# A change to a kernel

A Trainium2 kernel in raw Bass. Each change is traced through the code before it is run; then its result is given, and at the end why.

## The inputs

From the reference program:

~~~python
kernel_name = 'mk_adaln_d1_jaxref_r8_3aa023'
~~~

The reference program's inputs, by name, type and shape:

~~~text
L0_attn_x: float32 [4, 1024, 256]
L0_attn_Wk: float32 [256, 256]
L0_attn_bk: float32 [256]
L0_attn_Wv: float32 [256, 256]
L0_attn_bv: float32 [256]
L0_attn_Wr: float32 [256, 256]
L0_attn_br: float32 [256]
L0_attn_Wo: float32 [256, 256]
L0_attn_bo: float32 [256]
L0_attn_tmk: float32 [1, 1, 256]
L0_attn_tmv: float32 [1, 1, 256]
L0_attn_tmr: float32 [1, 1, 256]
L0_attn_time_decay: float32 [256]
L0_attn_time_first: float32 [256]
L0_ffn_gate_w: float32 [8, 256]
L0_ffn_Wg: float32 [8, 256, 64]
L0_ffn_Wu: float32 [8, 256, 64]
L0_ffn_Wd: float32 [8, 64, 256]
L0_ffn_sWg: float32 [256, 128]
L0_ffn_sWu: float32 [256, 128]
L0_ffn_sWd: float32 [128, 256]
L0_c: float32 [4, 256]
L0_wmod: float32 [256, 1536]
~~~

## The kernel

This version passes the check below. Parts that the changes do not touch are left out, as marked.

~~~python
from collections import namedtuple
from contextlib import ExitStack
import concourse.bass as bass
from concourse import mybir
ALU = mybir.AluOpType
ACT = mybir.ActivationFunctionType
AX = mybir.AxisListType
F32 = mybir.dt.float32
F32R = mybir.dt.float32r
P = 128
B, T, H = 4, 1024, 256
KH = H // P
CH = 512
TT = CH // P
NC = B * T // CH
E, M = 8, 64
NP = E * M // P
NB = NP + 1
EPS = 1e-5
START = -1e30
K, V, R, O = range(4)
EXP_SET = "natural_log_exp_and_others"
SILU_SET = "silu_and_others"
Chunk = namedtuple("Chunk", "n batch half")
def chunk(n):
    return Chunk(n, n // 2, n % 2)
def chunk_in_loop(i, offset):
    return Chunk(2 * i + offset, i + offset // 2, offset % 2)
def adaln_rwkv_moe(nc, x, Wk, bk, Wv, bv, Wr, br, Wo, bo, tmk, tmv, tmr, time_decay, time_first,
                   gate_w, Wg, Wu, Wd, sWg, sWu, sWd, cond, wmod, out):
    x_chunks = x.rearrange("b (g t p) h -> (b g) p t h", t=TT, p=P)
    out_chunks = out.rearrange("b (g t p) h -> (b g) p t h", t=TT, p=P)
    with ExitStack() as ctx:
        def sb(name, shape, dt=F32):
            return ctx.enter_context(nc.sbuf_tensor(name, shape, dt))
        def sem(name):
            return ctx.enter_context(nc.semaphore(name))
        ident = sb("ident", [P, P])
        ones_r = sb("ones_r", [P, P], F32R)
# ... lines 40 to 42 left out
        rows = sb("rows", [24, P])
        cols = sb("cols", [P, 24])
        condT = sb("condT", [P, 2 * B])
        decay = sb("decay", [P, KH])
        modc = sb("modc", [P, 4, KH, B])
        gb = sb("gb", [P, B, H])
        bo_b = sb("bo_b", [P, H])
# ... lines 50 to 52 left out
        bias_r = sb("bias_r", [P, B, H], F32R)
        WT = sb("WT", [P, 4, KH, H])
        WoG = sb("WoG", [P, B, KH, H])
# ... lines 56 to 62 left out
        x_in = [sb(f"x_in{h}", [P, TT, H]) for h in range(2)]
# ... lines 64 to 68 left out
        ev = sb("ev", [P, KH, CH])
# ... lines 70 to 80 left out
        wmod_sb = pool_x[:, :].rearrange("p (k q) -> p k q", k=KH)
        x1 = [pool_x[:, h * TT * H:(h + 1) * TT * H].rearrange("p (t h) -> p t h", t=TT) for h in range(2)]
# ... lines 83 to 89 left out
        ga = pool_a[:, NB * H:NB * H + B * H].rearrange("p (b h) -> p b h", b=B)
# ... lines 91 to 95 left out
        mm = [ctx.enter_context(nc.psum_tensor(f"mm{i}", [P, CH], F32)) for i in range(4)]
        yo = [ctx.enter_context(nc.psum_tensor(f"yo{i}", [P, CH], F32)) for i in range(2)]
        tp = ctx.enter_context(nc.psum_tensor("tp", [P, CH], F32))
        cb = ctx.enter_context(nc.psum_tensor("cb", [P, CH], F32))
# ... lines 100 to 115 left out
                self.h_done = sem(f"{name}_h_done")
        norm1, norm2 = Norm("n1"), Norm("n2")
        gabo = ga
        gmag = norm2.xn[:, :, :].rearrange("p (b g) h -> p b g h", b=2)
        rows_in, cond_in, sq_in, up_in, dn_in, bo_in, gw_in = (
            sem(n) for n in ("rows_in", "cond_in", "sq_in", "up_in", "dn_in", "bo_in", "gw_in"))
        consts_done, ident_done, sel_done = sem("consts_done"), sem("ident_done"), sem("sel_done")
        init_done = sem("init_done")
        cols_turned, cols_done, cond_done, decay_done, rest_done = (
            sem(n) for n in ("cols_turned", "cols_done", "cond_done", "decay_done", "rest_done"))
        modc_mm, modc_done, gates_mm, gates_step, gates_done = (
            sem(n) for n in ("modc_mm", "modc_done", "gates_mm", "gates_step", "gates_done"))
        bias_step, bias_done = sem("bias_step"), sem("bias_done")
        w_turned, wt_done, wog_done, gwt_done = (
            sem(n) for n in ("w_turned", "wt_done", "wog_done", "gwt_done"))
        up_hi_done, up_lo_done, wdg_done = sem("up_hi_done"), sem("up_lo_done"), sem("wdg_done")
# ... lines 132 to 136 left out
        kvr_done = sem("kvr_done")
# ... lines 138 to 175 left out
        ROUTE_STEPS = 19
        block = ctx.enter_context(nc.Block())
        def wait(eng, s, value):
            if not (isinstance(value, int) and value <= 0):
                eng.wait_ge(s, value)
        @block.sync
        def _(sp):
            def load(c, first=False):
                if not first:
                    wait(sp, x1_done, 2 * (c.n - 1))
                sp.dma_start(x_in[c.half][:, :, :], x_chunks[c.n]).then_inc(x_loaded[c.half], 16)
            def store(c):
                wait(sp, x2_done, 2 * (c.n + 1))
                sp.dma_start(out_chunks[c.n], x1[c.half][:, :, :]).then_inc(stored[c.half], 16)
            load(chunk(0), first=True)
            for h in range(2):
                sp.sem_inc(stored[h], 16)
            for kc in range(KH):
                sp.dma_start(wmod_sb[:, kc, :], wmod[kc * P:(kc + 1) * P, :]).then_inc(cond_in, 16)
            load(chunk(1), first=True)
            sp.dma_start(bo_b[:, :], bo.rearrange("(a h) -> a h", a=1).to_broadcast([P, H])
                         ).then_inc(bo_in, 16)
            for kc in range(KH):
                sp.dma_start(w_up[:, kc, 0, P:].rearrange("p (e m) -> p e m", m=M),
                             Wg[:, kc * P:(kc + 1) * P, :].rearrange("e p m -> p e m")).then_inc(up_in, 16)
                sp.dma_start(w_up[:, kc, 0, 0:P], sWg[kc * P:(kc + 1) * P, :]).then_inc(up_in, 16)
            sp.dma_start(w_dn[:, 1:, :], Wd.rearrange("(i e) m h -> (e m) i h", e=2)).then_inc(dn_in, 16)
            sp.dma_start(w_dn[:, 0, :], sWd).then_inc(dn_in, 16)
            load(chunk(2))
            with sp.Fori(0, 2) as i:
# ... lines 206 to 211 left out
            for h in range(2):
                sp.wait_ge(stored[h], 16 * (NC // 2 + 1))
        @block.gpsimd
        def _(pool):
            nc.gpsimd.memset(ident[:, :], 0.0).then_inc(consts_done, 1)
            nc.gpsimd.memset(sel_f[:, :, :], 0.0).then_inc(consts_done, 1)
            nc.gpsimd.memset(small[:, 0, :], EPS).then_inc(consts_done, 1)
            nc.gpsimd.memset(small[:, 1, :], -0.5).then_inc(consts_done, 1)
            nc.gpsimd.memset(small[:, 2, :], 0.0).then_inc(consts_done, 1)
            pool.wait_ge(consts_done, 5)
            nc.gpsimd.affine_select(out=ident[:, :], in_=ident[:, :], compare_op=ALU.not_equal, fill=1.0,
                                    base=0, pattern=[[-1, P]], channel_multiplier=1).then_inc(ident_done, 1)
            for part in range(2):
                pool.wait_ge(sel_done, part) if part else None
                nc.gpsimd.affine_select(
                    out=sel_f[:, :, :].rearrange("p i (e m) -> p i e m", m=M),
                    in_=sel_f[:, :, :].rearrange("p i (e m) -> p i e m", m=M),
                    compare_op=ALU.not_equal, fill=1.0, base=-E * part,
                    pattern=[[-2, NP], [-1, 2], [0, M]], channel_multiplier=1).then_inc(sel_done, 1)
            def rstd(norm, c):
                wait(pool, norm.mv_done, TT * (c.n + 1))
                wait(pool, norm.xn_done, TT * c.n)
                nc.gpsimd.tensor_tensor(norm.ve[:, :], norm.mv[:, :, 1], small[:, 0, :], ALU.add
                                        ).then_inc(norm.pool_step, 1)
                pool.wait_ge(norm.pool_step, 3 * c.n + 1)
                nc.gpsimd.tensor_tensor(norm.rstd[:, :], norm.ve[:, :], small[:, 1, :], ALU.pow
                                        ).then_inc(norm.pool_step, 1)
                pool.wait_ge(norm.pool_step, 3 * c.n + 2)
                nc.gpsimd.tensor_tensor(norm.mr[:, :], norm.mv[:, :, 0], norm.rstd[:, :], ALU.mult
                                        ).then_inc(norm.pool_step, 1)
                pool.wait_ge(norm.pool_step, 3 * c.n + 3)
                nc.gpsimd.tensor_tensor(norm.shift[:, :], small[:, 2, :], norm.mr[:, :], ALU.subtract
                                        ).then_inc(norm.rstd_done, 1)
            rstd(norm1, chunk(0))
            pool.wait_ge(up_hi_done, 4)
            for kc in range(KH):
                for gu in range(2):
                    nc.gpsimd.tensor_tensor(w_up_l[:, kc, gu, :], w_up[:, kc, gu, :],
                                            w_up_h[:, kc, gu, :].bitcast(F32), ALU.subtract
                                            ).then_inc(up_lo_done, 1)
            rstd(norm1, chunk(1))
            pool.wait_ge(dn_in, 32)
            pool.wait_ge(gates_step, 8 * B)
            for b in range(B):
                for e in range(NB):
                    nc.gpsimd.tensor_tensor(WdG[:, b, e, :], w_dn[:, e, :], gb[:, b, :], ALU.mult
                                            ).then_inc(wdg_done, 1)
            rstd(norm2, chunk(0))
            with pool.Fori(0, 3) as i:
                for offset in (1, 2):
                    rstd(norm1, chunk_in_loop(i, offset + 1))
# ... lines 263 to 265 left out
        def _(ac):
            def normalise(norm, src, c, pick_mod=True):
                wait(ac, norm.rstd_done, c.n + 1)
                wait(ac, norm.turned, KH * c.n)
                for t in range(TT):
                    nc.scalar.activation(norm.xn[:, t, :], src[:, t, :], ACT.Identity,
                                         bias=norm.shift[:, t:t + 1], scale=norm.rstd[:, t:t + 1]
                                         ).then_inc(norm.xn_done, 1)
                if pick_mod:
                    pick(norm, c)
            def pick(norm, c):
                if c.half == 0:
                    mod, first, done = (mod1, 0, mod1_done) if norm is norm1 else (mod2, 2, mod2_done)
                    nc.scalar.activation(mod[:, :, :], modc[:, first:first + 2, :, bass.ds(c.batch, 1)]
                                         .rearrange("p q k b -> p q (k b)"), ACT.Identity).then_inc(done, 1)
            def affine1(c, kc):
                ac.wait_ge(norm1.turned, KH * c.n + kc + 1)
                wait(ac, mixed_done, 3 * KH * c.n)
                ac.wait_ge(mod1_done, c.batch + 1)
                scale, shift = mod1[:, 1, kc:kc + 1], mod1[:, 0, kc:kc + 1]
                last = nc.scalar.activation(hT[c.half][:, kc, 1:CH + 1], tp[:, :], ACT.Identity,
                                            bias=shift, scale=scale)
                if c.half == 0:
                    last = nc.scalar.activation(hT[1][:, kc, 0:1], tp[:, CH - 1:CH], ACT.Identity,
                                                bias=shift, scale=scale)
                last.then_inc(norm1.h_done, 1)
            def affine2(c, kc):
                src = (tp, cb)[kc]
                ac.wait_ge(mod2_done, c.batch + 1)
                ac.wait_ge(norm2.turned, KH * c.n + kc + 1)
                scale, shift = mod2[:, 1, kc:kc + 1], mod2[:, 0, kc:kc + 1]
                nc.scalar.activation(h2_h[:, kc, :], src[:, :], ACT.Identity, bias=shift, scale=scale)
                nc.scalar.activation(h2[:, kc, :], src[:, :], ACT.Identity, bias=shift, scale=scale
                                     ).then_inc(norm2.h_done, 1)
            def add_bias(c, j):
                w, kc = divmod(j, KH)
                ac.wait_ge(kvr_mm, 3 * KH * c.n + j + 1)
                nc.scalar.activation(kvr[:, w, kc, :], mm[j % 4][:, :], ACT.Identity,
                                     bias=bias_cols[w][:, kc:kc + 1]).then_inc(kvr_done, 1)
            def part_mix(c, w):
                if w == 0:
                    wait(ac, kvr_mm, 3 * KH * c.n)
                for kc in range(KH):
                    if w == 0:
                        ac.wait_ge(norm1.h_done, KH * c.n + kc + 1)
                    nc.scalar.activation(mixed[:, w, kc, :], hT[c.half][:, kc, 0:CH], ACT.Identity,
                                         scale=rest[:, KH * w + kc:KH * w + kc + 1]).then_inc(part_mixed, 1)
            def state_exponentials(c):
                for n, j in enumerate((1, 0)):
                    ac.wait_ge(arg_done, 5 * c.n + 2 + n)
                    nc.scalar.activation(arg[:, j, :, :], arg[:, j, :, :], ACT.Exp).then_inc(exp_done, 1)
# ... lines 317 to 330 left out
            def tanh_r(c):
                ac.wait_ge(kvr_done, 3 * KH * (c.n + 1))
                nc.scalar.activation(sgm, sgm, ACT.Tanh, scale=0.5).then_inc(sgm_done, 1)
# ... lines 334 to 336 left out
            def project_and_scan(c, cur=None):
                add_bias(c, 0)
                add_bias(c, 1)
                if cur:
                    affine2(cur, 0)
                add_bias(c, 2)
                add_bias(c, 3)
                state_exponentials(c)
                if cur:
                    affine2(cur, 1)
                output_exponentials(c)
                add_bias(c, 4)
                add_bias(c, 5)
                if cur:
                    gap_exponential(cur)
                reciprocal_seed(c)
            def gap_exponential(c):
                ac.wait_ge(gap_done, c.n + 1)
                nc.scalar.activation(r1[:, 3, :], r1[:, 2, :], ACT.Exp).then_inc(gap_exp, 1)
# ... lines 356 to 382 left out
                    affine2(cur, 0)
                    affine2(cur, 1)
                    gap_exponential(cur)
            for r0, src in ((0, cond), (8, tmk), (10, tmv), (12, tmr), (14, bk), (16, bv), (18, br),
                            (20, time_decay), (22, time_first)):
                n = src.shape[0]
                ac.dma_start(rows[r0:r0 + n, :], src).then_inc(rows_in, 16)
            for w, src in enumerate((Wk, Wv, Wr, Wo)):
                ac.dma_start(w_nat[:, w, :, :], src.rearrange("(a p) h -> p a h", p=P)).then_inc(sq_in, 16)
            ac.dma_start(gw[:, :], gate_w).then_inc(gw_in, 16)
            for kc in range(KH):
                ac.dma_start(w_up[:, kc, 1, P:].rearrange("p (e m) -> p e m", m=M),
                             Wu[:, kc * P:(kc + 1) * P, :].rearrange("e p m -> p e m")).then_inc(up_in, 16)
                ac.dma_start(w_up[:, kc, 1, 0:P], sWu[kc * P:(kc + 1) * P, :]).then_inc(up_in, 16)
            nc.scalar.preload_act_table_set(SILU_SET)
            ac.wait_ge(cols_done, 1)
            nc.scalar.activation(condT[:, :], cols[:, 0:2 * B], ACT.Silu).then_inc(cond_done, 1)
            nc.scalar.preload_act_table_set(EXP_SET)
            nc.scalar.activation(decay[:, :], col["td"], ACT.Exp).then_inc(decay_done, 1)
            normalise(norm1, x_in[0], chunk(0), pick_mod=False)
            ac.wait_ge(modc_done, 4)
            pick(norm1, chunk(0))
            for kc in range(KH):
                affine1(chunk(0), kc)
            ac.wait_ge(rest_done, 1)
            for w in range(3):
                part_mix(chunk(0), w)
            for w in range(4):
                ac.wait_ge(w_turned, w + 1)
                nc.scalar.activation(WT[:, w, :, :], mm[w][:, :].rearrange("p (k h) -> p k h", k=KH),
                                     ACT.Identity, scale=-0.5 if w == O else 1.0).then_inc(wt_done, 1)
            ac.wait_ge(w_turned, 5)
            for dst in (gw_hl[:, :, 0:E], gwT[:, :, :]):
                nc.scalar.activation(dst, cb[:, 0:KH * E].rearrange("p (k e) -> p k e", k=KH),
                                     ACT.Identity).then_inc(gwt_done, 1)
            project_and_scan(chunk(0))
            ac.wait_ge(up_in, 8 * 16)
            for kc in range(KH):
                for gu in range(2):
                    nc.scalar.activation(w_up_h[:, kc, gu, :], w_up[:, kc, gu, :], ACT.Identity
                                         ).then_inc(up_hi_done, 1)
            step(None, chunk(0), chunk(1))
            with ac.Fori(0, 3) as i:
                for offset in (1, 2):
                    step(*(chunk_in_loop(i, offset + d) for d in (-1, 0, 1)))
# ... lines 428 to 434 left out
        def _(pe):
            def turn(norm, c, kc, dst):
                for t in range(TT):
                    last = nc.tensor.transpose(dst[:, t * P:(t + 1) * P], norm.xn[:, t, kc * P:(kc + 1) * P],
                                               ident[:, :])
                last.then_inc(norm.turned, 1)
            def turn1(c, kc, first=False):
                if kc == 0:
                    pe.wait_ge(norm1.xn_done, TT * (c.n + 1))
                    if not first:
                        pe.wait_ge(route_step, ROUTE_STEPS * (c.n - 2) + 1)
                else:
                    pe.wait_ge(norm1.h_done, KH * c.n + 1)
                turn(norm1, c, kc, tp)
# ... lines 449 to 452 left out
            def project(c, parts, first=False):
                for j in parts:
                    w, oc = divmod(j, KH)
                    if oc == 0:
                        pe.wait_ge(mixed_done, 3 * KH * c.n + KH * (w + 1))
                    if j >= 4:
                        pe.wait_ge(kvr_done, 3 * KH * c.n + j - 3)
                    elif not first:
                        if j % 2 == 0:
                            pe.wait_ge(silu_done, NB * (c.n - 2) + 4 + j // 2)
                        else:
                            pe.wait_ge(prod_done, NB * (c.n - 2) + 4 + j // 2)
                    for kc in range(KH):
                        last = nc.tensor.matmul(mm[j % 4][:, :], WT[:, w, kc, oc * P:(oc + 1) * P],
                                                mixed[:, w, kc, :], start=(kc == 0), stop=(kc == KH - 1))
                    last.then_inc(kvr_mm, 1)
            def output(c, tiles):
                pe.wait_ge(rw_done, c.n + 1)
                for t in tiles:
                    dst = yo[t // 2][:, (t % 2) * H:(t % 2 + 1) * H]
                    nc.tensor.matmul(dst, ones_r[:, :], bias_r[:, c.batch, :], start=True, stop=False)
                    for kc in range(KH):
                        last = nc.tensor.matmul(dst, rw[:, kc, t * P:(t + 1) * P], WoG[:, c.batch, kc, :],
                                                start=False, stop=(kc == KH - 1))
                last.then_inc(wo_mm, 1)
# ... lines 478 to 529 left out
            def step(prev, cur, nxt):
# ... lines 531 to 549 left out
                if prev:
                    up(prev, 8)
                    up(prev, 9)
                    if nxt:
                        pe.wait_ge(norm1.h_done, KH * (nxt.n + 1))
                    spread_comb(prev, 4)
                if nxt:
# ... lines 557 to 563 left out
                logits(cur)
                for t in range(1, TT):
                    down(prev, t)
            pe.wait_ge(ident_done, 1)
            pe.wait_ge(rows_in, 9 * 16)
            nc.tensor.transpose(mm[0][:, 0:24], rows[:, :], ident[0:24, 0:24]).then_inc(cols_turned, 1)
            pe.wait_ge(cond_done, 1)
            pe.wait_ge(cond_in, 2 * 16)
            for n, q in enumerate((0, 1, 3, 4)):
                for oc in range(KH):
                    for kc in range(KH):
                        at = (n * KH + oc) * B
                        last = nc.tensor.matmul(
                            mm[1][:, at:at + B], wmod_sb[:, kc, q * H + oc * P:q * H + (oc + 1) * P],
                            condT[:, :].rearrange("p (b k) -> p k b", k=KH)[:, kc, :],
                            start=(kc == 0), stop=(kc == KH - 1))
            last.then_inc(modc_mm, 1)
            pe.wait_ge(norm1.xn_done, TT)
            turn(norm1, chunk(0), 0, tp)
            pe.wait_ge(norm1.h_done, 1)
            turn(norm1, chunk(0), 1, tp)
            pe.wait_ge(sq_in, 4 * 16)
            pe.wait_ge(modc_done, 4)
            for w in range(4):
                for kc in range(KH):
                    for oc in range(KH):
                        last = nc.tensor.transpose(mm[w][:, kc * H + oc * P:kc * H + (oc + 1) * P],
                                                   w_nat[:, w, oc, kc * P:(kc + 1) * P], ident[:, :])
                last.then_inc(w_turned, 1)
            pe.wait_ge(gw_in, 16)
            for kc in range(KH):
                last = nc.tensor.transpose(cb[:, kc * E:(kc + 1) * E], gw[:, kc * P:(kc + 1) * P],
                                           ident[0:E, 0:E])
            last.then_inc(w_turned, 1)
            pe.wait_ge(wt_done, 4)
            pe.wait_ge(init_done, 1)
            project(chunk(0), range(6), first=True)
            for b in range(B):
                if b >= 2:
                    pe.wait_ge(gates_step, 8 * (b - 1))
                for g, q in enumerate((2, 5)):
                    for kc in range(KH):
                        last = nc.tensor.matmul(
                            yo[b % 2][:, g * H:(g + 1) * H],
                            condT[:, 2 * b + kc:2 * b + kc + 1].to_broadcast([P, P]),
                            wmod_sb[:, kc, q * H:(q + 1) * H], start=(kc == 0), stop=(kc == KH - 1))
                last.then_inc(gates_mm, 1)
            turn1(chunk(1), 0, first=True)
            turn1(chunk(1), 1)
            pe.wait_ge(bias_done, 2)
            pe.wait_ge(wog_done, B)
            output(chunk(0), (0, 1))
            output(chunk(0), (2, 3))
            pe.wait_ge(kvr_done, 3 * KH)
            project(chunk(1), range(4), first=True)
            turn2(chunk(0))
            project(chunk(1), range(4, 6))
            pe.wait_ge(gwt_done, 3)
# ... lines 622 to 638 left out
        def _(ve):
# ... lines 640 to 648 left out
            def stats1(c):
                stats(norm1, x_in[c.half], c, (x_loaded[c.half], 16 * (c.batch + 1)))
            def mix(c, w):
                for kc in range(KH):
                    ve.wait_ge(part_mixed, 3 * KH * c.n + KH * w + kc + 1)
                    nc.vector.scalar_tensor_tensor(
                        out=mixed[:, w, kc, :], in0=hT[c.half][:, kc, 1:CH + 1],
                        scalar=mix_cols[w][:, kc:kc + 1], in1=mixed[:, w, kc, :],
                        op0=ALU.mult, op1=ALU.add).then_inc(mixed_done, 1)
# ... lines 658 to 748 left out
            def route(c, n):
# ... lines 750 to 752 left out
                V = nc.vector
# ... lines 754 to 863 left out
            for e in range(E):
                nc.vector.memset(prio[:, :, e], float(E - e))
            nc.vector.memset(hT[0][:, :, 0:1], 0.0)
            nc.vector.memset(gmag[:, 0, 0, 0:P], 1.0).then_inc(bias_step, 1)
            nc.vector.memset(bias_r[:, :, :].bitcast(F32), 0.0).then_inc(bias_step, 1)
            ve.wait_ge(bias_step, 2)
            nc.vector.tensor_copy(ones_r[:, :], gmag[:, 0, 0, 0:P]).then_inc(bias_step, 1)
            ve.wait_ge(sel_done, 2)
            nc.vector.tensor_copy(sel[:, :, :], sel_f[:, :, :]).then_inc(init_done, 1)
            ve.wait_ge(cols_turned, 1)
            nc.vector.tensor_copy(cols[:, :], mm[0][:, 0:24]).then_inc(cols_done, 1)
            ve.wait_ge(cols_done, 1)
            nc.vector.tensor_scalar(rest[:, :], cols[:, 2 * B:2 * B + 3 * KH], -1.0, 1.0, ALU.mult, ALU.add
                                    ).then_inc(rest_done, 1)
            stats1(chunk(0))
            ve.wait_ge(modc_mm, 1)
            for n in range(4):
                nc.vector.tensor_scalar(modc[:, n, :, :],
                                        mm[1][:, n * KH * B:(n + 1) * KH * B].rearrange("p (k b) -> p k b", b=B),
                                        float(n % 2), None, ALU.add).then_inc(modc_done, 1)
            ve.wait_ge(decay_done, 1)
            nc.vector.tensor_scalar(decay[:, :], decay[:, :], -1.0, None, ALU.mult).then_inc(decay_done, 1)
            for w in range(3):
                mix(chunk(0), w)
            ve.wait_ge(decay_done, 2)
            scan_max(chunk(0))
            scan_bb(chunk(0))
            scan_aa(chunk(0))
            for n in range(5):
                out_sums(chunk(0), n)
            stats1(chunk(1))
            ve.wait_ge(bias_step, 3)
            for b in range(B):
                ve.wait_ge(gates_mm, b + 1)
                raw = yo[b % 2][:, :].rearrange("p (g h) -> p g h", g=2)
                for g, dst in enumerate((ga, gb)):
                    nc.vector.tensor_scalar(dst[:, b, :], raw[:, g, :], 0.0, 2.0, ALU.is_ge, ALU.mult
                                            ).then_inc(gates_step, 1)
                for g, dst in enumerate((ga, gb)):
                    ve.wait_ge(gates_step, 8 * b + g + 1)
                    nc.vector.scalar_tensor_tensor(out=gmag[:, b % 2, g, :], in0=dst[:, b, :], scalar=1.0,
                                                   in1=raw[:, g, :], op0=ALU.subtract, op1=ALU.mult
                                                   ).then_inc(gates_step, 1)
                for g in range(2):
                    ve.wait_ge(gates_step, 8 * b + g + 3)
                    nc.vector.tensor_scalar(gmag[:, b % 2, g, :], gmag[:, b % 2, g, :], 0.25, None, ALU.max
                                            ).then_inc(gates_step, 1)
                for g, dst in enumerate((ga, gb)):
                    ve.wait_ge(gates_step, 8 * b + g + 5)
                    nc.vector.scalar_tensor_tensor(out=dst[:, b, :], in0=dst[:, b, :], scalar=1.0,
                                                   in1=gmag[:, b % 2, g, :], op0=ALU.subtract, op1=ALU.mult
                                                   ).then_inc(gates_step, 1)
            ve.wait_ge(gates_step, 8 * B)
            ve.wait_ge(bo_in, 16)
            ve.wait_ge(wt_done, 4)
            for b in range(B):
                nc.vector.tensor_tensor(WoG[:, b, :, :], WT[:, O, :, :],
                                        ga[:, b, :].unsqueeze(1).to_broadcast([P, KH, H]), ALU.mult
                                        ).then_inc(wog_done, 1)
            ve.wait_ge(wog_done, B)
            nc.vector.tensor_tensor(gabo[:, :, :], ga[:, :, :], bo_b[:, :].unsqueeze(1).to_broadcast([P, B, H]),
                                    ALU.mult).then_inc(gates_done, 1)
            ve.wait_ge(gates_done, 1)
            nc.vector.tensor_copy(bias_r[0:1, :, :], gabo[0:1, :, :]).then_inc(bias_done, 1)
            nc.vector.tensor_copy(bias_r[32:33, :, :], gabo[32:33, :, :]).then_inc(bias_step, 1)
            ve.wait_ge(bias_step, 4)
            nc.vector.tensor_tensor(bias_r[32:33, :, :], gabo[32:33, :, :], bias_r[32:33, :, :].bitcast(F32),
                                    ALU.subtract).then_inc(bias_done, 1)
            for n in range(4):
                divide(chunk(0), n)
            mix(chunk(1), 0)
            mix(chunk(1), 1)
            ve.wait_ge(gwt_done, 2)
            nc.vector.tensor_tensor(gw_hl[:, :, E:2 * E], gwT[:, :, :], gw_hl[:, :, 0:E].bitcast(F32),
                                    ALU.subtract).then_inc(gwt_done, 1)
            residual1(chunk(0), 0)
            residual1(chunk(0), 1)
# ... lines 941 to 960 left out
                    weigh(last, e)
            for k in range(2):
                residual2(last, k)
_INS = ['L0_attn_x', 'L0_attn_Wk', 'L0_attn_bk', 'L0_attn_Wv', 'L0_attn_bv', 'L0_attn_Wr', 'L0_attn_br',
        'L0_attn_Wo', 'L0_attn_bo', 'L0_attn_tmk', 'L0_attn_tmv', 'L0_attn_tmr', 'L0_attn_time_decay',
        'L0_attn_time_first', 'L0_ffn_gate_w', 'L0_ffn_Wg', 'L0_ffn_Wu', 'L0_ffn_Wd', 'L0_ffn_sWg',
        'L0_ffn_sWu', 'L0_ffn_sWd', 'L0_c', 'L0_wmod']
_ROWS = {'L0_attn_bk', 'L0_attn_bv', 'L0_attn_br', 'L0_attn_tmk', 'L0_attn_tmv', 'L0_attn_tmr',
         'L0_attn_time_decay', 'L0_attn_time_first', 'L0_c'}
def kernel(**inputs):
    import numpy as _np
    import concourse.bacc as _bacc
    from concourse import mybir as _mybir
    from concourse.bass_utils import run_bass_kernel_spmd as _run
    nc = _bacc.Bacc("TRN2", target_bir_lowering=False, num_devices=1)
    arrays, args = {}, []
    for name in _INS:
        a = _np.ascontiguousarray(inputs[name])
        if name in _ROWS:
            a = a.reshape(-1, P)
        arrays[f"in_{name}_dram"] = a
        args.append(nc.dram_tensor(f"in_{name}_dram", a.shape, _mybir.dt.from_np(a.dtype), kind="ExternalInput").ap())
    out = nc.dram_tensor("out_0_dram", (B, T, H), F32, kind="ExternalOutput").ap()
# ... lines 984 to 987 left out
~~~

## The check

Each version is built for the chip and then run in the instruction-level simulator with its race detector on. The run must end, and the outputs must be finite and agree with the reference within bounds. A version can fail by a data race, a semaphore race, a deadlock, NaN or inf, wrong values, a read of memory that it has not written, or a refusal by the build. The simulator fills memory that was never written with NaN and refuses most reads of bytes that still belong to an earlier tile.

## Change 1, to the kernel above

~~~diff
--- before.py
+++ after.py
@@ -26,8 +26,7 @@
     return Chunk(n, n // 2, n % 2)
 def chunk_in_loop(i, offset):
     return Chunk(2 * i + offset, i + offset // 2, offset % 2)
-def adaln_rwkv_moe(nc, x, Wk, bk, Wv, bv, Wr, br, Wo, bo, tmk, tmv, tmr, time_decay, time_first,
-                   gate_w, Wg, Wu, Wd, sWg, sWu, sWd, cond, wmod, out):
+def adaln_rwkv_moe(nc, x, vectors, Wk, Wv, Wr, Wo, bo, gate_w, Wg, Wu, Wd, sWg, sWu, sWd, wmod, out):
     x_chunks = x.rearrange("b (g t p) h -> (b g) p t h", t=TT, p=P)
     out_chunks = out.rearrange("b (g t p) h -> (b g) p t h", t=TT, p=P)
     with ExitStack() as ctx:
@@ -116,16 +115,19 @@
                 self.h_done = sem(f"{name}_h_done")
         norm1, norm2 = Norm("n1"), Norm("n2")
         gabo = ga
-        gmag = norm2.xn[:, :, :].rearrange("p (b g) h -> p b g h", b=2)
+        gate_rows = norm2.xn[0:B, 0:2, :]
+        gate_size = norm2.xn[0:B, 2:4, :]
+        pick_row = ev[0:B, 0, :].rearrange("p (b n) -> p b n", n=P)
         rows_in, cond_in, sq_in, up_in, dn_in, bo_in, gw_in = (
             sem(n) for n in ("rows_in", "cond_in", "sq_in", "up_in", "dn_in", "bo_in", "gw_in"))
         consts_done, ident_done, sel_done = sem("consts_done"), sem("ident_done"), sem("sel_done")
         init_done = sem("init_done")
         cols_turned, cols_done, cond_done, decay_done, rest_done = (
             sem(n) for n in ("cols_turned", "cols_done", "cond_done", "decay_done", "rest_done"))
-        modc_mm, modc_done, gates_mm, gates_step, gates_done = (
-            sem(n) for n in ("modc_mm", "modc_done", "gates_mm", "gates_step", "gates_done"))
-        bias_step, bias_done = sem("bias_step"), sem("bias_done")
+        modc_mm, modc_done, gates_mm, gates_step, gates_spread, gates_done = (
+            sem(n) for n in ("modc_mm", "modc_done", "gates_mm", "gates_step", "gates_spread", "gates_done"))
+        ones_step, bias_cleared, gabo_done, bias_round, bias_done = (
+            sem(n) for n in ("ones_step", "bias_cleared", "gabo_done", "bias_round", "bias_done"))
         w_turned, wt_done, wog_done, gwt_done = (
             sem(n) for n in ("w_turned", "wt_done", "wog_done", "gwt_done"))
         up_hi_done, up_lo_done, wdg_done = sem("up_hi_done"), sem("up_lo_done"), sem("wdg_done")
@@ -190,8 +192,8 @@
             load(chunk(0), first=True)
             for h in range(2):
                 sp.sem_inc(stored[h], 16)
-            for kc in range(KH):
-                sp.dma_start(wmod_sb[:, kc, :], wmod[kc * P:(kc + 1) * P, :]).then_inc(cond_in, 16)
+            for q in (slice(0, 2 * H), slice(2 * H, 6 * H)):
+                sp.dma_start(wmod_sb[:, :, q], wmod[:, q].rearrange("(k p) q -> p k q", p=P)).then_inc(cond_in, 16)
             load(chunk(1), first=True)
             sp.dma_start(bo_b[:, :], bo.rearrange("(a h) -> a h", a=1).to_broadcast([P, H])
                          ).then_inc(bo_in, 16)
@@ -218,9 +220,13 @@
             nc.gpsimd.memset(small[:, 0, :], EPS).then_inc(consts_done, 1)
             nc.gpsimd.memset(small[:, 1, :], -0.5).then_inc(consts_done, 1)
             nc.gpsimd.memset(small[:, 2, :], 0.0).then_inc(consts_done, 1)
-            pool.wait_ge(consts_done, 5)
+            nc.gpsimd.memset(pick_row[:, :, :], 0.0).then_inc(consts_done, 1)
+            pool.wait_ge(consts_done, 6)
             nc.gpsimd.affine_select(out=ident[:, :], in_=ident[:, :], compare_op=ALU.not_equal, fill=1.0,
                                     base=0, pattern=[[-1, P]], channel_multiplier=1).then_inc(ident_done, 1)
+            nc.gpsimd.affine_select(out=pick_row[:, :, :], in_=pick_row[:, :, :], compare_op=ALU.not_equal,
+                                    fill=1.0, base=0, pattern=[[-1, B], [0, P]], channel_multiplier=1
+                                    ).then_inc(ident_done, 1)
             for part in range(2):
                 pool.wait_ge(sel_done, part) if part else None
                 nc.gpsimd.affine_select(
@@ -243,20 +249,33 @@
                 nc.gpsimd.tensor_tensor(norm.shift[:, :], small[:, 2, :], norm.mr[:, :], ALU.subtract
                                         ).then_inc(norm.rstd_done, 1)
             rstd(norm1, chunk(0))
+            pool.wait_ge(gates_done, 2 * B)
+            pool.wait_ge(wt_done, 4)
+            for b in range(B):
+                nc.gpsimd.tensor_tensor(WoG[:, b, :, :], WT[:, O, :, :],
+                                        ga[:, b, :].unsqueeze(1).to_broadcast([P, KH, H]), ALU.mult
+                                        ).then_inc(wog_done, 1)
+            pool.wait_ge(bo_in, 16)
+            pool.wait_ge(wog_done, B)
+            nc.gpsimd.tensor_tensor(gabo[0:33, :, :], ga[0:33, :, :],
+                                    bo_b[0:33, :].unsqueeze(1).to_broadcast([33, B, H]), ALU.mult
+                                    ).then_inc(gabo_done, 1)
+            rstd(norm1, chunk(1))
+            pool.wait_ge(bias_round, 2)
+            nc.gpsimd.tensor_tensor(bias_r[32:33, :, :], gabo[32:33, :, :], bias_r[32:33, :, :].bitcast(F32),
+                                    ALU.subtract).then_inc(bias_done, 1)
             pool.wait_ge(up_hi_done, 4)
             for kc in range(KH):
                 for gu in range(2):
                     nc.gpsimd.tensor_tensor(w_up_l[:, kc, gu, :], w_up[:, kc, gu, :],
                                             w_up_h[:, kc, gu, :].bitcast(F32), ALU.subtract
                                             ).then_inc(up_lo_done, 1)
-            rstd(norm1, chunk(1))
+            rstd(norm2, chunk(0))
             pool.wait_ge(dn_in, 32)
-            pool.wait_ge(gates_step, 8 * B)
             for b in range(B):
                 for e in range(NB):
                     nc.gpsimd.tensor_tensor(WdG[:, b, e, :], w_dn[:, e, :], gb[:, b, :], ALU.mult
                                             ).then_inc(wdg_done, 1)
-            rstd(norm2, chunk(0))
             with pool.Fori(0, 3) as i:
                 for offset in (1, 2):
                     rstd(norm1, chunk_in_loop(i, offset + 1))
@@ -383,10 +402,7 @@
                     affine2(cur, 0)
                     affine2(cur, 1)
                     gap_exponential(cur)
-            for r0, src in ((0, cond), (8, tmk), (10, tmv), (12, tmr), (14, bk), (16, bv), (18, br),
-                            (20, time_decay), (22, time_first)):
-                n = src.shape[0]
-                ac.dma_start(rows[r0:r0 + n, :], src).then_inc(rows_in, 16)
+            ac.dma_start(rows[:, :], vectors).then_inc(rows_in, 16)
             for w, src in enumerate((Wk, Wv, Wr, Wo)):
                 ac.dma_start(w_nat[:, w, :, :], src.rearrange("(a p) h -> p a h", p=P)).then_inc(sq_in, 16)
             ac.dma_start(gw[:, :], gate_w).then_inc(gw_in, 16)
@@ -400,28 +416,50 @@
             nc.scalar.preload_act_table_set(EXP_SET)
             nc.scalar.activation(decay[:, :], col["td"], ACT.Exp).then_inc(decay_done, 1)
             normalise(norm1, x_in[0], chunk(0), pick_mod=False)
-            ac.wait_ge(modc_done, 4)
+            ac.wait_ge(modc_done, 2)
             pick(norm1, chunk(0))
             for kc in range(KH):
                 affine1(chunk(0), kc)
             ac.wait_ge(rest_done, 1)
             for w in range(3):
                 part_mix(chunk(0), w)
-            for w in range(4):
-                ac.wait_ge(w_turned, w + 1)
-                nc.scalar.activation(WT[:, w, :, :], mm[w][:, :].rearrange("p (k h) -> p k h", k=KH),
-                                     ACT.Identity, scale=-0.5 if w == O else 1.0).then_inc(wt_done, 1)
             ac.wait_ge(w_turned, 5)
             for dst in (gw_hl[:, :, 0:E], gwT[:, :, :]):
                 nc.scalar.activation(dst, cb[:, 0:KH * E].rearrange("p (k e) -> p k e", k=KH),
                                      ACT.Identity).then_inc(gwt_done, 1)
-            project_and_scan(chunk(0))
+            for b in range(B):
+                ac.wait_ge(gates_spread, b + 1)
+                for g, dst in enumerate((ga, gb)):
+                    nc.scalar.activation(dst[:, b, :], yo[b % 2][:, g * H:(g + 1) * H], ACT.Identity
+                                         ).then_inc(gates_done, 1)
+            for j in range(4):
+                add_bias(chunk(0), j)
+            state_exponentials(chunk(0))
+            output_exponentials(chunk(0))
+            add_bias(chunk(0), 4)
+            add_bias(chunk(0), 5)
+            normalise(norm1, x_in[1], chunk(1))
+            affine1(chunk(1), 0)
+            affine1(chunk(1), 1)
+            part_mix(chunk(1), 0)
+            reciprocal_seed(chunk(0))
+            ac.wait_ge(gabo_done, 1)
+            ac.wait_ge(bias_cleared, 1)
+            for r in (0, 32):
+                nc.scalar.activation(bias_r[r:r + 1, :, :], gabo[r:r + 1, :, :], ACT.Identity
+                                     ).then_inc(bias_round, 1)
+            nc.scalar.preload_act_table_set(SILU_SET)
+            tanh_r(chunk(0))
+            part_mix(chunk(1), 1)
+            part_mix(chunk(1), 2)
             ac.wait_ge(up_in, 8 * 16)
             for kc in range(KH):
                 for gu in range(2):
                     nc.scalar.activation(w_up_h[:, kc, gu, :], w_up[:, kc, gu, :], ACT.Identity
                                          ).then_inc(up_hi_done, 1)
-            step(None, chunk(0), chunk(1))
+            nc.scalar.preload_act_table_set(EXP_SET)
+            normalise(norm2, x1[0], chunk(0))
+            project_and_scan(chunk(1), chunk(0))
             with ac.Fori(0, 3) as i:
                 for offset in (1, 2):
                     step(*(chunk_in_loop(i, offset + d) for d in (-1, 0, 1)))
@@ -564,58 +602,70 @@
                 logits(cur)
                 for t in range(1, TT):
                     down(prev, t)
-            pe.wait_ge(ident_done, 1)
-            pe.wait_ge(rows_in, 9 * 16)
-            nc.tensor.transpose(mm[0][:, 0:24], rows[:, :], ident[0:24, 0:24]).then_inc(cols_turned, 1)
-            pe.wait_ge(cond_done, 1)
-            pe.wait_ge(cond_in, 2 * 16)
-            for n, q in enumerate((0, 1, 3, 4)):
-                for oc in range(KH):
-                    for kc in range(KH):
-                        at = (n * KH + oc) * B
-                        last = nc.tensor.matmul(
-                            mm[1][:, at:at + B], wmod_sb[:, kc, q * H + oc * P:q * H + (oc + 1) * P],
-                            condT[:, :].rearrange("p (b k) -> p k b", k=KH)[:, kc, :],
-                            start=(kc == 0), stop=(kc == KH - 1))
-            last.then_inc(modc_mm, 1)
-            pe.wait_ge(norm1.xn_done, TT)
-            turn(norm1, chunk(0), 0, tp)
-            pe.wait_ge(norm1.h_done, 1)
-            turn(norm1, chunk(0), 1, tp)
-            pe.wait_ge(sq_in, 4 * 16)
-            pe.wait_ge(modc_done, 4)
-            for w in range(4):
+            pe.wait_ge(ident_done, 2)
+            pe.wait_ge(rows_in, 16)
+            nc.tensor.transpose(yo[1][:, 0:24], rows[:, :], ident[0:24, 0:24]).then_inc(cols_turned, 1)
+            def turn_weights(w):
+                pe.wait_ge(sq_in, 4 * 16)
                 for kc in range(KH):
                     for oc in range(KH):
                         last = nc.tensor.transpose(mm[w][:, kc * H + oc * P:kc * H + (oc + 1) * P],
                                                    w_nat[:, w, oc, kc * P:(kc + 1) * P], ident[:, :])
                 last.then_inc(w_turned, 1)
+            def modulation(n, q):
+                for oc in range(KH):
+                    for kc in range(KH):
+                        at = (n * KH + oc) * B
+                        last = nc.tensor.matmul(
+                            cb[:, at:at + B], wmod_sb[:, kc, q * H + oc * P:q * H + (oc + 1) * P],
+                            condT[:, :].rearrange("p (b k) -> p k b", k=KH)[:, kc, :],
+                            start=(kc == 0), stop=(kc == KH - 1))
+                last.then_inc(modc_mm, 1)
+            pe.wait_ge(cond_done, 1)
+            pe.wait_ge(cond_in, 16)
+            modulation(0, 0)
+            modulation(1, 1)
+            pe.wait_ge(norm1.xn_done, TT)
+            turn(norm1, chunk(0), 0, tp)
+            turn_weights(K)
+            pe.wait_ge(norm1.h_done, 1)
+            turn(norm1, chunk(0), 1, tp)
+            for w in (V, R, O):
+                turn_weights(w)
+            pe.wait_ge(cond_in, 2 * 16)
+            modulation(2, 3)
+            modulation(3, 4)
+            for g, q in enumerate((2, 5)):
+                for kc in range(KH):
+                    last = nc.tensor.matmul(
+                        yo[0][0:B, g * H:(g + 1) * H],
+                        condT[:, :].rearrange("p (b k) -> p k b", k=KH)[:, kc, :],
+                        wmod_sb[:, kc, q * H:(q + 1) * H], start=(kc == 0), stop=(kc == KH - 1))
+            last.then_inc(gates_mm, 1)
             pe.wait_ge(gw_in, 16)
+            pe.wait_ge(modc_done, 4)
             for kc in range(KH):
                 last = nc.tensor.transpose(cb[:, kc * E:(kc + 1) * E], gw[:, kc * P:(kc + 1) * P],
                                            ident[0:E, 0:E])
             last.then_inc(w_turned, 1)
+            pe.wait_ge(gates_step, 4)
+            for b in range(B):
+                if b >= 2:
+                    pe.wait_ge(gates_done, 2 * (b - 1))
+                nc.tensor.matmul(yo[b % 2][:, :], pick_row[:, b, :],
+                                 gate_rows.rearrange("p g h -> p (g h)"), start=True, stop=True
+                                 ).then_inc(gates_spread, 1)
             pe.wait_ge(wt_done, 4)
             pe.wait_ge(init_done, 1)
             project(chunk(0), range(6), first=True)
-            for b in range(B):
-                if b >= 2:
-                    pe.wait_ge(gates_step, 8 * (b - 1))
-                for g, q in enumerate((2, 5)):
-                    for kc in range(KH):
-                        last = nc.tensor.matmul(
-                            yo[b % 2][:, g * H:(g + 1) * H],
-                            condT[:, 2 * b + kc:2 * b + kc + 1].to_broadcast([P, P]),
-                            wmod_sb[:, kc, q * H:(q + 1) * H], start=(kc == 0), stop=(kc == KH - 1))
-                last.then_inc(gates_mm, 1)
             turn1(chunk(1), 0, first=True)
             turn1(chunk(1), 1)
-            pe.wait_ge(bias_done, 2)
-            pe.wait_ge(wog_done, B)
+            pe.wait_ge(kvr_done, 3 * KH)
+            project(chunk(1), range(2), first=True)
+            pe.wait_ge(bias_done, 1)
             output(chunk(0), (0, 1))
             output(chunk(0), (2, 3))
-            pe.wait_ge(kvr_done, 3 * KH)
-            project(chunk(1), range(4), first=True)
+            project(chunk(1), range(2, 4), first=True)
             turn2(chunk(0))
             project(chunk(1), range(4, 6))
             pe.wait_ge(gwt_done, 3)
@@ -864,74 +914,57 @@
             for e in range(E):
                 nc.vector.memset(prio[:, :, e], float(E - e))
             nc.vector.memset(hT[0][:, :, 0:1], 0.0)
-            nc.vector.memset(gmag[:, 0, 0, 0:P], 1.0).then_inc(bias_step, 1)
-            nc.vector.memset(bias_r[:, :, :].bitcast(F32), 0.0).then_inc(bias_step, 1)
-            ve.wait_ge(bias_step, 2)
-            nc.vector.tensor_copy(ones_r[:, :], gmag[:, 0, 0, 0:P]).then_inc(bias_step, 1)
+            nc.vector.memset(bias_r[:, :, :].bitcast(F32), 0.0).then_inc(bias_cleared, 1)
+            nc.vector.memset(norm2.xn[:, 3, 0:P], 1.0).then_inc(ones_step, 1)
+            ve.wait_ge(ones_step, 1)
+            nc.vector.tensor_copy(ones_r[:, :], norm2.xn[:, 3, 0:P]).then_inc(ones_step, 1)
             ve.wait_ge(sel_done, 2)
             nc.vector.tensor_copy(sel[:, :, :], sel_f[:, :, :]).then_inc(init_done, 1)
             ve.wait_ge(cols_turned, 1)
-            nc.vector.tensor_copy(cols[:, :], mm[0][:, 0:24]).then_inc(cols_done, 1)
+            nc.vector.tensor_copy(cols[:, :], yo[1][:, 0:24]).then_inc(cols_done, 1)
             ve.wait_ge(cols_done, 1)
             nc.vector.tensor_scalar(rest[:, :], cols[:, 2 * B:2 * B + 3 * KH], -1.0, 1.0, ALU.mult, ALU.add
                                     ).then_inc(rest_done, 1)
             stats1(chunk(0))
-            ve.wait_ge(modc_mm, 1)
-            for n in range(4):
+            def modulation_out(n):
+                ve.wait_ge(modc_mm, n + 1)
                 nc.vector.tensor_scalar(modc[:, n, :, :],
-                                        mm[1][:, n * KH * B:(n + 1) * KH * B].rearrange("p (k b) -> p k b", b=B),
+                                        cb[:, n * KH * B:(n + 1) * KH * B].rearrange("p (k b) -> p k b", b=B),
                                         float(n % 2), None, ALU.add).then_inc(modc_done, 1)
+            modulation_out(0)
+            modulation_out(1)
             ve.wait_ge(decay_done, 1)
             nc.vector.tensor_scalar(decay[:, :], decay[:, :], -1.0, None, ALU.mult).then_inc(decay_done, 1)
+            for w in range(4):
+                ve.wait_ge(w_turned, w + 1)
+                nc.vector.tensor_scalar(WT[:, w, :, :], mm[w][:, :].rearrange("p (k h) -> p k h", k=KH),
+                                        -0.5 if w == O else 1.0, None, ALU.mult).then_inc(wt_done, 1)
+            modulation_out(2)
+            modulation_out(3)
+            raw = yo[0][0:B, :].rearrange("p (g h) -> p g h", g=2)
+            ve.wait_ge(gates_mm, 1)
+            ve.wait_ge(ones_step, 2)
+            nc.vector.tensor_scalar(gate_rows, raw, 0.0, 2.0, ALU.is_ge, ALU.mult).then_inc(gates_step, 1)
+            ve.wait_ge(gates_step, 1)
+            nc.vector.scalar_tensor_tensor(out=gate_size, in0=gate_rows, scalar=1.0, in1=raw,
+                                           op0=ALU.subtract, op1=ALU.mult).then_inc(gates_step, 1)
+            ve.wait_ge(gates_step, 2)
+            nc.vector.tensor_scalar(gate_size, gate_size, 0.25, None, ALU.max).then_inc(gates_step, 1)
+            ve.wait_ge(gates_step, 3)
+            nc.vector.scalar_tensor_tensor(out=gate_rows, in0=gate_rows, scalar=1.0, in1=gate_size,
+                                           op0=ALU.subtract, op1=ALU.mult).then_inc(gates_step, 1)
             for w in range(3):
                 mix(chunk(0), w)
+            stats1(chunk(1))
             ve.wait_ge(decay_done, 2)
             scan_max(chunk(0))
             scan_bb(chunk(0))
             scan_aa(chunk(0))
             for n in range(5):
                 out_sums(chunk(0), n)
-            stats1(chunk(1))
-            ve.wait_ge(bias_step, 3)
-            for b in range(B):
-                ve.wait_ge(gates_mm, b + 1)
-                raw = yo[b % 2][:, :].rearrange("p (g h) -> p g h", g=2)
-                for g, dst in enumerate((ga, gb)):
-                    nc.vector.tensor_scalar(dst[:, b, :], raw[:, g, :], 0.0, 2.0, ALU.is_ge, ALU.mult
-                                            ).then_inc(gates_step, 1)
-                for g, dst in enumerate((ga, gb)):
-                    ve.wait_ge(gates_step, 8 * b + g + 1)
-                    nc.vector.scalar_tensor_tensor(out=gmag[:, b % 2, g, :], in0=dst[:, b, :], scalar=1.0,
-                                                   in1=raw[:, g, :], op0=ALU.subtract, op1=ALU.mult
-                                                   ).then_inc(gates_step, 1)
-                for g in range(2):
-                    ve.wait_ge(gates_step, 8 * b + g + 3)
-                    nc.vector.tensor_scalar(gmag[:, b % 2, g, :], gmag[:, b % 2, g, :], 0.25, None, ALU.max
-                                            ).then_inc(gates_step, 1)
-                for g, dst in enumerate((ga, gb)):
-                    ve.wait_ge(gates_step, 8 * b + g + 5)
-                    nc.vector.scalar_tensor_tensor(out=dst[:, b, :], in0=dst[:, b, :], scalar=1.0,
-                                                   in1=gmag[:, b % 2, g, :], op0=ALU.subtract, op1=ALU.mult
-                                                   ).then_inc(gates_step, 1)
-            ve.wait_ge(gates_step, 8 * B)
-            ve.wait_ge(bo_in, 16)
-            ve.wait_ge(wt_done, 4)
-            for b in range(B):
-                nc.vector.tensor_tensor(WoG[:, b, :, :], WT[:, O, :, :],
-                                        ga[:, b, :].unsqueeze(1).to_broadcast([P, KH, H]), ALU.mult
-                                        ).then_inc(wog_done, 1)
-            ve.wait_ge(wog_done, B)
-            nc.vector.tensor_tensor(gabo[:, :, :], ga[:, :, :], bo_b[:, :].unsqueeze(1).to_broadcast([P, B, H]),
-                                    ALU.mult).then_inc(gates_done, 1)
-            ve.wait_ge(gates_done, 1)
-            nc.vector.tensor_copy(bias_r[0:1, :, :], gabo[0:1, :, :]).then_inc(bias_done, 1)
-            nc.vector.tensor_copy(bias_r[32:33, :, :], gabo[32:33, :, :]).then_inc(bias_step, 1)
-            ve.wait_ge(bias_step, 4)
-            nc.vector.tensor_tensor(bias_r[32:33, :, :], gabo[32:33, :, :], bias_r[32:33, :, :].bitcast(F32),
-                                    ALU.subtract).then_inc(bias_done, 1)
+            mix(chunk(1), 0)
             for n in range(4):
                 divide(chunk(0), n)
-            mix(chunk(1), 0)
             mix(chunk(1), 1)
             ve.wait_ge(gwt_done, 2)
             nc.vector.tensor_tensor(gw_hl[:, :, E:2 * E], gwT[:, :, :], gw_hl[:, :, 0:E].bitcast(F32),
@@ -961,23 +994,22 @@
                     weigh(last, e)
             for k in range(2):
                 residual2(last, k)
-_INS = ['L0_attn_x', 'L0_attn_Wk', 'L0_attn_bk', 'L0_attn_Wv', 'L0_attn_bv', 'L0_attn_Wr', 'L0_attn_br',
-        'L0_attn_Wo', 'L0_attn_bo', 'L0_attn_tmk', 'L0_attn_tmv', 'L0_attn_tmr', 'L0_attn_time_decay',
-        'L0_attn_time_first', 'L0_ffn_gate_w', 'L0_ffn_Wg', 'L0_ffn_Wu', 'L0_ffn_Wd', 'L0_ffn_sWg',
-        'L0_ffn_sWu', 'L0_ffn_sWd', 'L0_c', 'L0_wmod']
-_ROWS = {'L0_attn_bk', 'L0_attn_bv', 'L0_attn_br', 'L0_attn_tmk', 'L0_attn_tmv', 'L0_attn_tmr',
-         'L0_attn_time_decay', 'L0_attn_time_first', 'L0_c'}
+_INS = ['L0_attn_Wk', 'L0_attn_Wv', 'L0_attn_Wr', 'L0_attn_Wo', 'L0_attn_bo', 'L0_ffn_gate_w', 'L0_ffn_Wg',
+        'L0_ffn_Wu', 'L0_ffn_Wd', 'L0_ffn_sWg', 'L0_ffn_sWu', 'L0_ffn_sWd', 'L0_wmod']
+_ROWS = ['L0_c', 'L0_attn_tmk', 'L0_attn_tmv', 'L0_attn_tmr', 'L0_attn_bk', 'L0_attn_bv', 'L0_attn_br',
+         'L0_attn_time_decay', 'L0_attn_time_first']
 def kernel(**inputs):
     import numpy as _np
     import concourse.bacc as _bacc
     from concourse import mybir as _mybir
     from concourse.bass_utils import run_bass_kernel_spmd as _run
     nc = _bacc.Bacc("TRN2", target_bir_lowering=False, num_devices=1)
+    given = {'L0_attn_x': inputs['L0_attn_x'],
+             'vectors': _np.concatenate([_np.asarray(inputs[name]).reshape(-1, P) for name in _ROWS])}
+    given.update((name, inputs[name]) for name in _INS)
     arrays, args = {}, []
-    for name in _INS:
-        a = _np.ascontiguousarray(inputs[name])
-        if name in _ROWS:
-            a = a.reshape(-1, P)
+    for name, value in given.items():
+        a = _np.ascontiguousarray(value)
         arrays[f"in_{name}_dram"] = a
         args.append(nc.dram_tensor(f"in_{name}_dram", a.shape, _mybir.dt.from_np(a.dtype), kind="ExternalInput").ap())
     out = nc.dram_tensor("out_0_dram", (B, T, H), F32, kind="ExternalOutput").ap()
~~~

### Trace

1. Hunks in order.
 - Signature: nine small inputs become `vectors`, [24, P].
 - Buffers: `gmag` becomes `gate_rows` and `gate_size` in `norm2.xn[0:4]`; `pick_row` lies in `ev[0:4, 0, :]`. `bias_step` splits into `ones_step`, `bias_cleared` and `bias_round`; `gabo_done` and `gates_spread` are new.
 - SP: the wmod loads split by columns 0:512 and 512:1536, both on `cond_in`.
 - Pool: builds `pick_row`; takes over WoG, gabo and the bias low part; norm2's rstd moves before WdG.
 - ACT: one `rows` load; WT copies leave; gate copies, bias rounding and an unrolled first step arrive.
 - PE: `cols` go to yo[1], modulation to `cb` with an increment per n, gates to yo[0][0:4], then a spread matmul.
 - DVE: `modulation_out`, WT and four gate operations replace the per-batch loop.
 - Host: concatenates the vectors.

2. Are the rows still in their old places? The `_ROWS` order is c (8 rows of 128), tmk, tmv, tmr, bk, bv, br, decay, first (2 each): 24 rows, matching the old starts 0, 8, 10, ..., 22. One DMA, so `rows_in` 16 is its full count. `given` goes x, vectors, Wk, Wv, Wr, Wo, bo, gate_w, Wg, Wu, Wd, sWg, sWu, sWd, wmod, which is the new signature order.

3. Is `pick_row` legal and live? It is 4 x 512 values, viewed as [4, 4, 128]. The memset raises `consts_done` to 6 and the wait is 6; affine_select fills 1 where partition equals b, and PE waits `ident_done` 2. The spread matmul has K=4, M=128, N=512, one bank. Later users of `ev` are partly left out, but chunk 0's scan inputs follow `add_bias`, which waits `kvr_mm`, and PE issues `project` after all four spreads. The Trainium skill states that matmuls complete in program order.

4. Could `ones_r` see gate data? `norm2.xn[:, 3, 0:P]` overlaps `gate_size`, but DVE waits `ones_step` 2 after the copy before its first gate operation. Each gate operation waits for its predecessor, 1, 2, 3, and PE waits 4. The arithmetic is the old one on four partitions.

5. Spread and ga/gb. Trips b=0 and b=1 write yo[0] and yo[1]; yo[0] was read by DVE before `gates_step` 4, and the `cols` read of yo[1] lies upstream of `cond_done`. b=2 waits `gates_done` 2, both reads of b=0; b=3 waits 4. These banks are closed.

6. Bias path. Pool waits `gates_done` 8 and `wt_done` 4, writes WoG, waits `wog_done` 4, then overwrites ga as gabo. ACT waits `gabo_done` and `bias_cleared`, writes rows 0 and 32, and Pool subtracts after `bias_round` 2. PE's `bias_done` 1 therefore carries WoG, both rows and the clearing. No operand of Pool is in PSUM.

7. Does startup deadlock? PE turns K before waiting `h_done` 1; ACT's `affine1` needs `modc_done` 2 only, from modulations 0 and 1. DVE gets `w_turned` 1 to 4, then modulation_out(2), (3), and PE's gw transposes wait `modc_done` 4. ACT waits `w_turned` 5, then `gates_spread`. Chunk 1 statistics precede the scans, so Pool's rstd(norm1, 1) can run once gabo is done. PE's project(chunk 1, range(2)) needs `mixed_done` 8, from mix(chunk 1, 0) before divide; range(2, 4) needs 10, from mix(chunk 1, 1) after divide. Both are fed. No cycle appears in the printed lines.

8. Can the first modulation start on the right bytes? SP now issues two DMAs back to back:
 `for q in (slice(0, 2 * H), slice(2 * H, 6 * H)): ... .then_inc(cond_in, 16)`.
 No wait stands between them. PE has `pe.wait_ge(cond_in, 16)` before `modulation(0, 0)`, while the final value is 32. Previously the only wait was `cond_in, 2 * 16`, the total of both.

9. Is 16 evidence of the first DMA? The Trainium skill says a DMA's 16 arrives as separate increments from engines that finish independently, and that two DMAs in flight sharing one semaphore can satisfy a wait with a mixture of their increments. Example: 13 from the first plus 3 from the second give 16 with three engines' partitions of columns 0:512 still unwritten. Issue from one SP queue does not cure this, since completion is not FIFO per issuing engine. `cond_done` concerns condT only and orders neither load. The wait can thus be met by different increments, and the wmod_sb read is unordered with its load as a consequence.

10. Do older waits share this form? `sq_in` waits 4*16 of four loads, `up_in` 8*16 of eight, `dn_in` 32 of two, and `x_loaded` is split by half, with reuse held by `x1_done`. Those wait for totals; the `cond_in` 16 wait is a partial count with both loads in flight.

11. Is `cb` shared safely? `modulation(0, 0)` increments `modc_mm` to 1 and PE continues at once into `modulation(1, 1)`, writing columns 8:16 of the same bank. DVE's `modulation_out(0)` waits `modc_mm` 1 and reads columns 0:8. Nothing orders the read against the second write group, on the same bank and quadrants. The skill calls that a collision even with disjoint columns. modulation(2) is separated by `h_done` 1, which follows `modc_done` 2; modulation(3) against modulation_out(2) repeats the hazard. This is a second fault.

12. Remaining places: the wmod_sb bytes alias x1, but residual1 follows `output`, behind all wmod reads. WdG reads gb after `gates_done` 8. Several bodies (step, route, divide and others) are left out and are not counted.

13. Weighing: the ambiguous wait on `cond_in` exists on every schedule and is met before the first modulation matmul. The `cb` bank overlap comes after it. The forecast is a semaphore race at `pe.wait_ge(cond_in, 16)`, with a PSUM bank conflict on `cb` as the next candidate.

Verdict before the run: it fails with a semaphore race (chance of passing: 8 in 100).

### Result

The version failed with a semaphore race.

~~~text
SemaphoreRace: PE (I-839) waits for semaphore $115 cond_in >= 16, which can be met by SP (I-55) (incremented it to 16) and also by SP (I-56) (incremented it to 32): on hardware the wait may pass after either.
~~~

## Trying a fix

Steps 8 and 9 found this: PE (I-839) waits for cond_in at 16, which SP (I-55) and SP (I-56), raising it to 16 and 32, can both meet. Each wmod load needs its own count. Step 11's overlap on cb is closed too, by modulation_out waiting for pairs.

~~~diff
--- before.py
+++ after.py
@@ -122,5 +122,5 @@
             sem(n) for n in ("rows_in", "cond_in", "sq_in", "up_in", "dn_in", "bo_in", "gw_in"))
         consts_done, ident_done, sel_done = sem("consts_done"), sem("ident_done"), sem("sel_done")
-        init_done = sem("init_done")
+        init_done, cond_hi_in = sem("init_done"), sem("cond_hi_in")
         cols_turned, cols_done, cond_done, decay_done, rest_done = (
             sem(n) for n in ("cols_turned", "cols_done", "cond_done", "decay_done", "rest_done"))
@@ -193,6 +193,6 @@
             for h in range(2):
                 sp.sem_inc(stored[h], 16)
-            for q in (slice(0, 2 * H), slice(2 * H, 6 * H)):
-                sp.dma_start(wmod_sb[:, :, q], wmod[:, q].rearrange("(k p) q -> p k q", p=P)).then_inc(cond_in, 16)
+            for q, loaded in ((slice(0, 2 * H), cond_in), (slice(2 * H, 6 * H), cond_hi_in)):
+                sp.dma_start(wmod_sb[:, :, q], wmod[:, q].rearrange("(k p) q -> p k q", p=P)).then_inc(loaded, 16)
             load(chunk(1), first=True)
             sp.dma_start(bo_b[:, :], bo.rearrange("(a h) -> a h", a=1).to_broadcast([P, H])
@@ -633,5 +633,5 @@
             for w in (V, R, O):
                 turn_weights(w)
-            pe.wait_ge(cond_in, 2 * 16)
+            pe.wait_ge(cond_hi_in, 16)
             modulation(2, 3)
             modulation(3, 4)
@@ -928,5 +928,5 @@
             stats1(chunk(0))
             def modulation_out(n):
-                ve.wait_ge(modc_mm, n + 1)
+                ve.wait_ge(modc_mm, 2 * (n // 2 + 1))
                 nc.vector.tensor_scalar(modc[:, n, :, :],
                                         cb[:, n * KH * B:(n + 1) * KH * B].rearrange("p (k b) -> p k b", b=B),
~~~

Each load raises its own semaphore to 16, the full count. Blocks 0 and 1 lie in columns 0:512; blocks 2 to 5 lie in the rest, behind cond_hi_in. DVE waits modc_mm 2, 2, 4, 4, which PE reaches without waiting on the reads held back, so no cycle arises. One semaphore is added. The remaining risk is an ordering fault in left-out bodies, such as stats or the scans, moved by the new startup order and hidden so far. Chance of passing: 73 in 100.

The patched version failed with a data race.

~~~text
RaceCondition: Serialization hazard (Pool instruction with Q7 core 0 reading SBUF partitions 32-47 then Pool instruction with Q7 core 2 reading SBUF partitions 32-47): the earlier instruction is Pool instruction #29 and engine Pool is only synchronized with Pool instructions through #28 when the current instruction issues; two Q7 cores both reading, or both writing, the same 16 SBUF partitions at the same time can corrupt data and hang the Pool engine (seen on trn2 hardware). Make the Pool engine wait for the earlier instruction's completion before it issues the current one.
Earlier instruction:
I-175 :  PL TensorTensor wait:S[bias_round]>=2 out=[dt.float32r@bias_r_set+32768:[[1024, 1], [1, 1024]]] in=[dt.float32@pool_a_set+83200:[[2560, 1], [1, 1024]], dt.float32@bias_r_set+32768:[[1024, 1], [1, 1024]]] op=AluOpType.subtract  update:S[bias_done]++1
Current instruction:
[cut]
~~~

### A second try, on top of the first

The first fault is gone: no wait on cond_in is named now, and a race that it hid shows. I-175, Pool instruction #29, is the subtraction on bias_r[32:33] that change 1 moved from DVE to Pool. The cores are counted from the operand's start partition, so core 0 serves partition 32 there. In a full-height instruction core 2 serves partitions 32 to 47. The current instruction is cut from the message; the next in the code is the first w_up_l subtraction. Before it Pool waits only for up_hi_done 4, which ACT raises without waiting for bias_done, so Pool is synchronized only through #28. A repair needs a Pool wait on bias_done 1 after the subtraction. In front of it, bias_round 2 already follows ACT's normalise of chunk 1, hence rstd_done 2 and #28.

~~~diff
--- before.py
+++ after.py
@@ -265,4 +265,5 @@
             nc.gpsimd.tensor_tensor(bias_r[32:33, :, :], gabo[32:33, :, :], bias_r[32:33, :, :].bitcast(F32),
                                     ALU.subtract).then_inc(bias_done, 1)
+            pool.wait_ge(bias_done, 1)
             pool.wait_ge(up_hi_done, 4)
             for kc in range(KH):
~~~

Only the subtraction increments bias_done, once, so Pool cannot pass 1 before both the read and the write at partition 32 are complete. Its inputs need ACT's rounding, which needs nothing later from Pool, so the wait adds no cycle. Every later printed Pool instruction starts at partition 0 and keeps the same core mapping. What remains is a third fault in code left out or in the new startup order, which this stop may still hide. Chance of passing: 80 in 100.

The patched version passed the check.

The run confirms the split counts and Pool's `bias_done` wait together; it was not run on a chip. The patch cures both reported faults. It gives up starting `modulation_out(0)` and `modulation_out(2)` one increment earlier, and any Pool work alongside the bias subtraction. No run tested the `modc_mm` hunk alone, so its need is not proven by one. The first forecast looked for the hidden fault in left-out bodies, but it lay in printed Pool lines.

## Why change 1 failed

For two DMAs in flight on one semaphore, of the counts on that semaphore only the total of both shows that either has landed. The rule comes from the message and from the Trainium skill's page on DMA bandwidth and descriptors. Before the change the loads shared `cond_in` too, but its only wait was `2 * 16`, the total. On a chip the first modulation matmuls could read unloaded weights, so a chip is harmed too (not run).

The second fault has another rule: in a Pool compute instruction the Q7 cores are counted from the operand's start partition, and nothing holds one core back while another still works on the previous instruction. Two neighbouring Pool instructions that start at different partitions can therefore put two cores on the same 16 partitions. A wait on the earlier one's completion prevents it. Before the change the bias subtraction ran on DVE, which has no such cores, and no printed Pool instruction started off partition 0. The second message reports this hazard as seen on trn2 hardware.

The trace in hindsight. The forecast was right about the reported fault; steps 8 and 9 decided it. Step 12 rested on left-out lines: that `residual1` is held behind `output` cannot be read from the printed code.

The trace missed the second fault. Step 6 followed the data through the bias subtraction and checked that no Pool operand is in PSUM, but did not ask which cores serve partition 32, nor what Pool issues next.

Step 11's overlap is real by the printed code and the PSUM page, though neither message shows it. The patched version does not have it: `2 * (n // 2 + 1)` gives waits 2, 2, 4, 4, and `h_done` 1 already keeps `modulation(2, 3)` behind the first two reads.

To carry over. When a change splits one wait for the total of several DMAs into earlier partial waits, check that each load waited for separately has its own semaphore, or that the later load is issued only after the earlier one's full count has arrived. When a matmul group's single increment becomes one per part, check that no reader can run while a later part writes the same PSUM bank in the same quadrant. When an operation on a few partitions moves to Pool, compare its start partition with those of the Pool instructions before and after it, and look for a completion wait where two different cores would touch the same 16 partitions.
